# A change to a kernel

A Trainium2 kernel in raw Bass. Each change is traced through the code before it is run; then its result is given, and at the end why.

## The inputs

The reference program's inputs, by name, type and shape:

~~~text
x: float32 [32, 64, 128]
ctx_1024: float32 [32, 1601, 128]
mask_BxS2_ik0: int32 [32, 1601]
mask_1x1xSxS2_bk1: bool [1, 1, 64, 1601]
mask_BxSxS2_bk1: bool [32, 64, 1601]
L0_xattn_Wq: float32 [128, 128]
L0_xattn_bq: float32 [128]
L0_xattn_Wk: float32 [128, 128]
L0_xattn_bk: float32 [128]
L0_xattn_Wv: float32 [128, 128]
L0_xattn_bv: float32 [128]
L0_attn_W_to: float32 [64, 128]
L0_attn_log_decay: float32 [32]
L0_attn_frequencies: float32 [32]
L0_attn_W_from: float32 [128, 64]
L0_attn_ln1_g: float32 [128]
L0_attn_ln1_b: float32 [128]
L0_attn_ln3_g: float32 [128]
L0_attn_ln3_b: float32 [128]
L0_attn_W_ffn1: float32 [512, 128]
L0_attn_b_ffn1: float32 [512]
L0_attn_W_ffn2: float32 [128, 512]
L0_attn_b_ffn2: float32 [128]
L0_ffn_Wg: float32 [128, 16]
L0_ffn_w1: float32 [16, 128, 512]
L0_ffn_w2: float32 [16, 512, 128]
L1_xattn_Wq: float32 [128, 128]
L1_attn_W_attn: float32 [128, 256]
L1_attn_b_attn: float32 [256]
L1_attn_W_k2: float32 [128, 128]
L1_attn_b_k2: float32 [128]
L1_attn_W_proj: float32 [128, 128]
L1_attn_b_proj: float32 [128]
L1_ffn_uzman_embeddings: float32 [8, 128]
L1_ffn_W1: float32 [8, 128, 512]
L1_ffn_b1: float32 [8, 512]
L1_ffn_W2: float32 [8, 512, 128]
L1_ffn_b2: float32 [8, 128]
L1_ffn_onbellek_durumu: float32 [8]
L2_xattn_W_q: float32 [128, 128]
L2_xattn_W_k: float32 [128, 128]
L2_xattn_W_v: float32 [128, 128]
L2_xattn_W_o: float32 [128, 128]
L2_attn_W_in: float32 [512, 128]
L2_attn_conv_w: float32 [256, 1, 4]
L2_attn_conv_b: float32 [256]
L2_attn_W_x: float32 [96, 256]
L2_attn_W_dt: float32 [256, 64]
L2_attn_b_dt: float32 [256]
L2_attn_log_A: float32 [256, 16]
L2_attn_D_param: float32 [256]
L2_attn_W_out: float32 [128, 256]
L2_attn_ln_w: float32 [128]
L2_attn_ln_b: float32 [128]
L2_ffn_W_base: float32 [128, 128]
L2_ffn_b_base: float32 [128]
L2_ffn_Wd1: float32 [8, 128, 32]
L2_ffn_bd1: float32 [8, 32]
L2_ffn_Wd2: float32 [8, 32, 128]
L2_ffn_bd2: float32 [8, 128]
L2_ffn_Wa_down: float32 [8, 128, 64]
L2_ffn_ba_down: float32 [8, 64]
L2_ffn_Wa_up: float32 [8, 64, 128]
L2_ffn_ba_up: float32 [8, 128]
L3_xattn_Wq: float32 [128, 128]
L3_xattn_bq: float32 [128]
L3_xattn_Wk: float32 [128, 128]
L3_xattn_bk: float32 [128]
L3_xattn_Wv: float32 [128, 128]
L3_xattn_bv: float32 [128]
L3_attn_w_qkv: float32 [384, 128]
L3_attn_w_out: float32 [128, 128]
L3_ffn_w_gate: float32 [352, 128]
L3_ffn_w_up: float32 [352, 128]
L3_ffn_w_down: float32 [128, 352]
~~~

## The kernel

This version passes the check below. Parts that the changes do not touch are left out, as marked.

~~~python
from contextlib import ExitStack
import numpy as np
import concourse.bass as bass
from concourse import mybir
F32 = mybir.dt.float32
BF16 = mybir.dt.bfloat16
I32 = mybir.dt.int32
U32 = mybir.dt.uint32
U8 = mybir.dt.uint8
ALU = mybir.AluOpType
ACT = mybir.ActivationFunctionType
AX = mybir.AxisListType
P = 128
B, S, D = 32, 64, 128
TOK = B * S
NT = TOK // P
KEYS = 1601
KC = -(-KEYS // P)
KREST = KEYS - (KC - 1) * P
SPANS = [(k, min(512, KEYS - k)) for k in range(0, KEYS, 512)]
H, DH = 16, 8
EPS = 1e-5
OUT = -2.0 ** 100
class Steps:
    def __init__(self, sem, *parts):
        self.sem, self.where, self.order, self.next = sem, {}, [], 0
        base = 0
        for times, names, *copies in parts:
            for i, n in enumerate(names):
                assert n not in self.where, n
                self.where[n] = (base + i + 1, len(names))
            self.order += names * times
            base += times * len(names)
    def at(self, name, t=0):
        first, per = self.where[name]
        return self.sem, t * per + first
    def before(self, name, t, rounds=1):
        first, per = self.where[name]
        assert first - rounds * per >= 1, name
        return self.sem, t * per + (first - rounds * per)
    def did(self, name):
        assert self.order[self.next] == name, (self.order[self.next], name)
        self.next += 1
        return self.sem
class RoundSteps(Steps):
    def __init__(self, sem, names, body):
        super().__init__(sem, (1, names), (1, body))
        self.body, self.start = body, len(names)
    def inc(self, name):
        skipped = 0
        while self.order[self.next] != name:
            assert self.next >= self.start, (self.order[self.next], name)
            skipped += 1
            self.advance()
        self.advance()
        return self.sem, 1 + skipped
    def advance(self):
        self.next = self.next + 1 if self.next + 1 < len(self.order) else self.start
    def did(self, name):
        sem, amount = self.inc(name)
        assert amount == 1, name
        return sem
class Core:
    def __init__(self, nc, ctx, a):
        self.nc, self.a = nc, a
        self.sb = lambda name, shape, dt=F32: ctx.enter_context(nc.sbuf_tensor(name, shape, dt))
        self.x = self.sb("x", [P, NT, D])
        self.xn = self.sb("xn", [P, NT, D])
        self.xnT = self.sb("xnT", [P, TOK])
        self.ident = self.sb("ident", [P, P])
        self.eps = self.sb("eps", [P, 1])
        self.ahead = self.sb("ahead", [P, 1])
# ... lines 73 to 79 left out
class Stage:
    def __init__(self, core, name):
        self.core, self.nc, self.name, self.ctx = core, core.nc, name, ExitStack()
# ... lines 83 to 86 left out
    def sb(self, name, shape, dt=F32):
        return self.ctx.enter_context(self.nc.sbuf_tensor(f"{self.name}_{name}", shape, dt))
    def ps(self, name, shape):
        return self.ctx.enter_context(self.nc.psum_tensor(f"{self.name}_ps_{name}", shape, F32))
    def sem(self, name):
        return self.ctx.enter_context(self.nc.semaphore(f"{self.name}_{name}"))
    def block(self):
        return self.ctx.enter_context(self.nc.Block())
class Norm:
    def __init__(self, c, tag="ln", x=None, xn=None, xnT=None, gain=None, bias=None, turned=True, of=None):
        self.x, self.xn = (c.x, c.xn) if x is None else (x, xn)
        self.xnT = c.xnT if xnT is None else xnT
        self.tag, self.gain, self.bias, self.turned, self.of = tag, gain, bias, turned, of
        name = lambda n: f"{tag}_{n}"
        self.V = [name(n) for n in LN_STEPS_V + ["T2"] * turned]
        self.A = [name(n) for n in LN_STEPS_A if turned or n[0] != "T"]
        self.P = [name(f"PT{i}") for i in range(4 if turned else 0)]
LN_STEPS_V = [n for i in range(5) for n in [f"stats{i}", f"aggregate{i}"] * (i < 4) + [f"{n}{i - 1}" for n in ("rstd", "shift", "xn")] * (i > 0)]
LN_STEPS_A = ["std0", "std1", "xn0", "std2", "T0", "xn1", "std3", "T1", "xn2", "xn3", "T3"]
# ... lines 106 to 114 stand in the diff
            dve.wait_ge(*A.at(f"{n.of}_xn{i}"))
        for j in range(4 * i, 4 * i + 4):
            last = nc.vector.bn_stats(c.stats[:, j, :], n.x[:, j, :])
        last.then_inc(V.did(f"{g}_stats{i}"), 1)
        dve.wait_ge(*V.at(f"{g}_stats{i}"))
        for j in range(4 * i, 4 * i + 4):
            last = nc.vector.bn_aggr(c.mean_var[:, j, :], c.stats[:, j, :])
        last.then_inc(V.did(f"{g}_aggregate{i}"), 1)
    def normalised(i):
        at = slice(4 * i, 4 * i + 4)
        dve.wait_ge(*A.at(f"{g}_std{i}"))
        nc.vector.reciprocal(c.rstd[:, at], c.std[:, at]).then_inc(V.did(f"{g}_rstd{i}"), 1)
        dve.wait_ge(*V.at(f"{g}_rstd{i}"))
        nc.vector.scalar_tensor_tensor(out=c.shift[:, at], in0=c.mean_var[:, at, 0], scalar=-1.0, in1=c.rstd[:, at],
                                       op0=ALU.mult, op1=ALU.mult).then_inc(V.did(f"{g}_shift{i}"), 1)
        for j in (4 * i, 4 * i + 1):
# ... lines 131 to 136 stand in the diff
            measured(i + 1)
        normalised(i)
    if n.turned:
        dve.wait_ge(*PE.at(f"{g}_PT2"))
        dst = n.xnT[:, 512 * 2:512 * 2 + 512]
        if n.gain is None:
            nc.vector.tensor_copy(dst, tp[0]).then_inc(V.did(f"{g}_T2"), 1)
        else:
            nc.vector.tensor_scalar(dst, tp[0], n.gain, n.bias, ALU.mult, ALU.add).then_inc(V.did(f"{g}_T2"), 1)
def ln_scalar(c, act, V, A, PE, tp, n=None, between=None):
    nc, n = c.nc, n or Norm(c)
    g, between = n.tag, between or {}
    def deviation(i):
        act.wait_ge(*V.at(f"{g}_aggregate{i}"))
        nc.scalar.activation(c.std[:, 4 * i:4 * i + 4], c.mean_var[:, 4 * i:4 * i + 4, 1], ACT.Sqrt, bias=c.eps[:, 0:1])\
            .then_inc(A.did(f"{g}_std{i}"), 1)
    def normalised(i):
        act.wait_ge(*V.at(f"{g}_shift{i}"))
        for j in (4 * i + 2, 4 * i + 3):
            last = nc.scalar.activation(n.xn[:, j, :], n.x[:, j, :], ACT.Identity, bias=c.shift[:, j:j + 1], scale=c.rstd[:, j:j + 1])
        last.then_inc(A.did(f"{g}_xn{i}"), 1)
        if f"xn{i}" in between:
            between[f"xn{i}"]()
    def copied(i):
        act.wait_ge(*PE.at(f"{g}_PT{i}"))
        dst = n.xnT[:, 512 * i:512 * i + 512]
        if n.gain is None:
            nc.scalar.copy(dst, tp[i % 2]).then_inc(A.did(f"{g}_T{i}"), 1)
        else:
            nc.scalar.activation(dst, tp[i % 2], ACT.Identity, bias=n.bias, scale=n.gain).then_inc(A.did(f"{g}_T{i}"), 1)
        if f"T{i}" in between:
            between[f"T{i}"]()
    if g == "ln":
        nc.scalar.activation(c.ahead[:, :], c.eps[:, :], ACT.Sqrt)
    deviation(0)
    deviation(1)
    normalised(0)
    deviation(2)
    if n.turned:
        copied(0)
    normalised(1)
    deviation(3)
    if n.turned:
        copied(1)
    normalised(2)
    normalised(3)
    if n.turned:
        copied(3)
def ln_tensor(c, pe, V, A, PE, tp, n=None, between=None):
# ... lines 186 to 200 left out
def start(c):
    with Stage(c, "start") as s:
        nc, a = c.nc, c.a
        loaded, eps_set = s.sem("loaded"), s.sem("eps_set")
        block = s.block()
        @block.sync
        def _(sp):
            sp.dma_start(c.x[:, :, :], a["x"].rearrange("(t p) d -> p t d", p=P)).then_inc(loaded, 16)
            sp.dma_start(c.ident[:, :], a["c_ident"]).then_inc(loaded, 16)
# ... lines 210 to 222 left out
def cross_attention(c, name, mask_name, mask_rows):
    NG = len(SPANS)
    wide = [w for _, w in SPANS]
    indicated = mask_rows != 1
    UNITS = ["T00", "T10", "T01", "T11", "T02", "T12", "T03", "T13", "p0", "p1", "p2", "p3"]
    with Stage(c, name) as s:
# ... lines 229 to 233 left out
        out_ = s.sb("out_keys", [P, 3, KEYS], BF16)
# ... lines 235 to 255 left out
        v_round = lambda r: ([f"T1{g}_{r}" for g in (0, 1, 2)] * (r < NT) + (["T13_0", "qbk", "xbv"] if r == 0 else []) +
# ... lines 257 to 271 left out
        V = Steps(s.sem("vector_steps"), (1, LN_V + [f"q{i}" for i in range(4)] + [n for r in range(NT + 2) for n in v_round(r)]))
        A = Steps(s.sem("scalar_steps"), (1, LN_A + [n for r in range(NT + 2) for n in a_round(r)]))
        PE = Steps(s.sem("tensor_steps"), (1, LN_P + [f"q{i}" for i in range(4)] + [n for r in range(NT + 2) for n in p_round(r)]))
        tp = [turn[:, i, :] for i in (0, 1)]
# ... lines 276 to 349 left out
        def _(pe):
# ... lines 351 to 423 left out
            for r in range(1, NT + 2):
                scoring, using, finishing = r < NT, r <= NT, r >= 2
# ... lines 426 to 458 left out
        def _(dve):
# ... lines 460 to 465 left out
            def masked(r, g):
# ... lines 467 to 476 left out
                nc.vector.tensor_tensor_reduce(out=sc[:, r % 2, at], in0=scores[:, (4 * r + g) % 3, 0:wide[g]], in1=out_[:, r % 3, at],
                                               scale=1.0, scalar=3 * OUT, op0=ALU.add, op1=ALU.max, accum_out=gmx[:, g:g + 1])\
# ... lines 479 to 484 left out
            for r in range(NT + 2):
                scoring, using, finishing = r < NT, 1 <= r <= NT, r >= 2
# ... lines 487 to 554 left out
def causal_cross_attention(c, name):
    with Stage(c, name) as s:
        nc, a = c.nc, c.a
        G = NT // 4
# ... lines 559 to 568 left out
        loaded = s.sem("loaded")
        V = Steps(s.sem("vector_steps"), (1, LN_V + ["keysT2", "keysT3", "max0", "neg0", "max1", "neg1"] +
                                          [f"{n}{g}" for g in range(G) for n in ["rinv", "oT"] + ["next_max", "next_neg"] * (g < 2) + ["x"]]))
        A = Steps(s.sem("scalar_steps"), (1, ["ident_b"] + LN_A[0:8] + ["square", "mask_b"] + LN_A[8:9] + ["keysT0"] + LN_A[9:10] +
                                          ["keysT1"] + LN_A[10:11] +
                                          ["qk0", "qk1", "exp0", "qk2", "probsT0", "exp1", "qk3", "probsT1", "exp2", "probsT2", "exp3",
                                           "probsT3"]))
        PE = Steps(s.sem("tensor_steps"), (1, LN_P[0:2] + ["square", "keysT0", "keysT1"] + LN_P[2:3] + ["keysT2", "keysT3"] + LN_P[3:4] +
                                           ["qk0", "qk1", "scores0", "qk2", "scores1", "qk3", "probsT0", "oT0", "scores2", "out0", "probsT1", "oT1",
                                            "scores3", "out1", "probsT2", "oT2", "out2", "probsT3", "oT3", "out3"]))
        maxed = lambda g: V.at(f"max{g}" if g < 2 else f"next_max{g - 2}")
        negated = lambda g: V.at(f"neg{g}" if g < 2 else f"next_neg{g - 2}")
        tp = [turn[:, i, :] for i in (0, 1)]
# ... lines 582 to 585 left out
        def _(sp):
            sp.dma_start(w[:, :], a[f"{name}_Wq"]).then_inc(loaded, 16)
            for b in (0, 1):
                src = a["ctx"].rearrange("(t b) k d -> b k t d", b=2)[b, 0:S, :, :]
# ... lines 590 to 637 left out
            def result(g):
                pe.wait_ge(*V.at(f"oT{g}"))
                if g >= 1:
                    pe.wait_ge(*V.at(f"x{g - 1}"))
                for i in range(4):
                    last = nc.tensor.matmul(pout[:, P * i:P * i + P], oT[:, g % 2, i, :], wT[:, :], start=True, stop=True)
                last.then_inc(PE.did(f"out{g}"), 1)
# ... lines 645 to 739 left out
def of(tag, *names):
    return [f"{tag}_{n}" for n in names]
def self_attention(c, name):
    G = NT // 4
# ... lines 744 to 761 left out
        straight, turned = ({n: [s.sb(f"{m}_{n}{u}", [P, 512]) for u in (0, 1)] for n in "kq"} for m in ("straight", "turned"))
# ... lines 763 to 765 left out
        loaded, filled, cleared = s.sem("loaded"), s.sem("filled"), s.sem("cleared")
        added = {n: s.sem(f"{n}_added") for n in "kq"}
        V = Steps(s.sem("vector_steps"), (1, LN_V))
        A = Steps(s.sem("scalar_steps"), (1, LN_A))
        PE = Steps(s.sem("tensor_steps"), (1, LN_P))
        tp = [h.turn[:, 0, :], h.turn[:, 1, :]]
        eight = lambda m: m.rearrange("p (b q) -> p b q", q=S)
        wide = lambda m: m[:, :].unsqueeze(1).broadcast_to([P, 8, S])
# ... lines 774 to 928 left out
    G = NT // 4
# ... lines 930 to 951 left out
        causal, strict, gate = s.sb("causal", [P, S]), s.sb("strict", [P, S]), s.sb("gate", [P, 1])
# ... lines 953 to 959 left out
        loaded, prepared, filled, biased = s.sem("loaded"), s.sem("prepared"), s.sem("filled"), s.sem("biased")
        v_made, e_made, y_made, y2_made, total_made = (s.sem(n) for n in ("v_made", "e_made", "y_made", "y2_made", "total_made"))
        V = Steps(s.sem("vector_steps"), (1, LN_V))
        A = Steps(s.sem("scalar_steps"), (1, LN_A))
        PE = Steps(s.sem("tensor_steps"), (1, LN_P))
        tp = [h.turn[:, 0, :], h.turn[:, 1, :]]
# ... lines 966 to 1163 left out
        w1, b1 = s.sb("w1", [P, 4 * D]), s.sb("b1", [P, 4])
        w2, b2 = s.sb("w2", [P, 4, D]), s.sb("b2", [P, D])
# ... lines 1166 to 1176 left out
        h, hT = s.sb("h", [P, NT, D]), s.sb("hT", [P, TOK])
# ... lines 1178 to 1182 left out
        step = s.ps("step", [P, 4, 512])
        big = s.ps("big", [P, 2, 512])
        angles, gains, loaded = s.sem("angles"), s.sem("gains"), s.sem("loaded")
        n1 = Norm(c, turned=False)
        n2 = Norm(c, "in", c.xn, h, hT, cols[:, 0:1], cols[:, 1:2], of="ln")
        n3 = Norm(c, "ff", x2, h, hT, cols[:, 2:3], cols[:, 3:4])
        V = Steps(s.sem("vector_steps"),
                  (1, ["z0", "rot"] + n1.V + n2.V + [f"u{i}" for i in range(4)] +
                   ["decay", "half2", "cosine", "part0", "part1", "factor0", "factor1", "rot0", "rot1", "rot_u", "rot_z"]),
                  (S, ["clip"]), (1, ["x2_0", "x2_1", "x2_2", "x2_3"] + n3.V + ["b2s", "x2b", "xb"]), (4, ["x"]))
        A = Steps(s.sem("scalar_steps"), (1, n1.A + n2.A + ["omega", "tilt", "sine", "half"] + n3.A),
                  (4, [f"g{i}" for i in range(4)]))
        PE = Steps(s.sem("tensor_steps"), (1, n2.P + [f"u{i}" for i in range(4)] + ["inputs"]), (S, ["step"]),
                   (1, ["from0", "from1", "from2", "from3"] + n3.P),
                   (1, [f"h{i}_{k}" for i in (0, 1) for k in range(4)] + ["out0"] + [f"h2_{k}" for k in range(4)] + ["out1"] +
                    [f"h3_{k}" for k in range(4)] + ["out2", "out3"]))
        tp = [turn[:, i, :] for i in (0, 1)]
# ... lines 1200 to 1251 left out
            def hidden(i):
                pe.wait_ge(*(V.at("ff_T2") if i == 2 else A.at(f"ff_T{i}")))
                for k in range(4):
                    if i >= 1:
                        pe.wait_ge(*A.at(f"g{k}", i - 1))
                    nc.tensor.matmul(step[:, k, :], w1[:, P * k:P * k + P], hT[:, 512 * i:512 * i + 512], start=True, stop=True)\
                        .then_inc(PE.did(f"h{i}_{k}"), 1)
# ... lines 1259 to 1346 left out
def capacity_experts(c, name):
    E, CAP, F = 16, TOK // 16, 512
    FC = F // P
# ... lines 1350 to 1355 left out
        mx, total, gate = s.sb("mx", [P, NT]), s.sb("total", [P, NT]), s.sb("gate", [P, NT])
# ... lines 1357 to 1363 left out
        base, near, far = s.sb("base", [P, NT]), s.sb("near", [P, NT]), s.sb("far", [P, NT])
# ... lines 1365 to 1370 left out
        hT = s.sb("hT", [P, 2, FC, P])
# ... lines 1372 to 1377 left out
        loaded, zeroed, sent = s.sem("loaded"), s.sem("zeroed"), s.sem("sent")
# ... lines 1379 to 1382 left out
        V = Steps(s.sem("vector_steps"),
                  (1, LN_V + ["zero", "ones", "logits", "mx", "less", "total", "gate"] + [f"top{i}" for i in range(NT)] +
                   [f"topi{i}" for i in range(NT)] + ["best", "hot", "sums"] +
                   [f"{w}{k}" for k in scans for w in ("head", "tail")] + ["place0", "place", "mine", "loc", "valid", "base", "near",
                    "far1", "far", "to", "near1", "near2", "frm", "weight", "sT0", "sT2"]),
                  (1, [f"out{e}" for e in range(E)] + [f"x{t}" for t in range(NT)]))
# ... lines 1389 to 1561 left out
def routed_experts(c, name):
    E, F = 8, 512
    FC = F // P
    with Stage(c, name) as s:
# ... lines 1566 to 1594 left out
        BLOCKS, AHEAD = 4 * E, 3
# ... lines 1596 to 1789 left out
def selective_scan_layer(c, name):
    N, R, HALF, TH, TK = 16, 64, 2, 2, 1024
    TILES = TK // P
    K = TH * N
    DT_MIN, DT_MAX = 0.001, 0.1
    with Stage(c, name) as s:
# ... lines 1796 to 2073 left out
        def _(act):
# ... lines 2075 to 2105 left out
            def decay(k, hf):
# ... lines 2107 to 2109 left out
                nc.scalar.activation(seq(da[:, k % 2, hf, :])[:, :, 1:S], seq(half(dt, hf, th))[:, :, 1:S], ACT.Exp,
                                     scale=na[:, hf, n:n + 1]).then_inc(A.did(f"da{k}_{hf}"), 1)
# ... lines 2112 to 2136 left out
def chosen_adapters(c, name):
    E, HID, R = 8, 32, 64
    with Stage(c, name) as s:
# ... lines 2140 to 2191 left out
        def _(pe):
# ... lines 2193 to 2196 left out
            def hidden(i, k):
                if i >= 1:
                    pe.wait_ge(*A.at(f"hid{i - 1}_{k}"))
                nc.tensor.matmul(ps[:, k, :], wd1[:, P * k:P * k + P], c.xnT[:, 512 * i:512 * i + 512], start=True, stop=True)\
                    .then_inc(PE.did(f"hid{i}_{k}"), 1)
# ... lines 2202 to 2236 left out
            def up(i):
# ... lines 2238 to 2240 left out
                for j in range(4):
                    part = slice(P * j, P * j + P)
                    dst = ps[:, 6 + i % 2, part]
# ... lines 2244 to 2254 left out
        def _(dve):
# ... lines 2256 to 2258 left out
            nc.vector.tensor_scalar(negative[:, :], c.ident[:, :], -1.0, None, ALU.mult).then_inc(V.did("negative"), 1)
            dve.wait_ge(*V.at("ln_xn3"))
            dve.wait_ge(*A.at("ln_xn3"))
# ... lines 2262 to 2265 left out
            def summed(i, e):
                dve.wait_ge(*A.at(f"sq{i}_{e}"))
                nc.vector.tensor_reduce(loss[:, e, 8 * i:8 * i + 8], seq(sq[:, e % 4, :]), AX.X, ALU.add).then_inc(V.did(f"loss{i}_{e}"), 1)
# ... lines 2269 to 2284 left out
            nc.vector.tensor_reduce(least[:, :], full[:, :, :].rearrange("p e b -> p b e"), AX.X, ALU.min).then_inc(V.did("least"), 1)
# ... lines 2286 to 2291 left out
            nc.vector.tensor_reduce(most[:, :], vote[:, :, :].rearrange("p e b -> p b e"), AX.X, ALU.max).then_inc(V.did("most"), 1)
# ... lines 2293 to 2302 left out
            nc.vector.tensor_reduce(hot8[:, :], own[:, :, :].rearrange("p e b -> p b e"), AX.X, ALU.add).then_inc(V.did("hot8"), 1)
            dve.wait_ge(*V.at("hot8"))
            def finished(i):
                dve.wait_ge(*PE.at(f"out{i}"))
                xs = c.x[:, 4 * i:4 * i + 4, :].rearrange("p i d -> p (i d)")
                nc.vector.tensor_tensor(xs, ps[:, 6 + i % 2, :], xs, ALU.add).then_inc(V.did(f"x{i}"), 1)
# ... lines 2309 to 2322 left out
        def _(act):
            ln_scalar(c, act, V, A, PE, tp)
            act.wait_ge(loaded, 192)
            def hidden(i, k):
                act.wait_ge(*PE.at(f"hid{i}_{k}"))
                if i >= 2:
                    act.wait_ge(*PE.at(f"rec{i - 2}_{4 * k + 3}"))
                nc.scalar.activation(hid[:, i % 2, k, :], ps[:, k, :], ACT.Relu, bias=bd1[:, k:k + 1]).then_inc(A.did(f"hid{i}_{k}"), 1)
            def square(i, e):
                n = tested.index((i, e)) - 4
# ... lines 2333 to 2337 left out
                else:
                    act.wait_ge(*V.at(f"diff{i}_{e}"))
                    nc.scalar.activation(sq[:, e % 4, :], diff[:, tested.index((i, e)) // 2 % 2, :], ACT.Square).then_inc(A.did(f"sq{i}_{e}"), 1)
            hidden(0, 0)
            hidden(0, 1)
            for i, e in pairs:
                square(i, e + 1)
                square(i, e)
                if e % 4 == 2 and i < 3:
                    hidden(i + 1, e // 4)
            for i in range(4):
                for k in range(4):
                    act.wait_ge(*PE.at(f"ad{i}_{k}"))
                    if i >= 2:
# ... lines 2352 to 2410 stand in the diff
        wguT = s.sb("wguT", [P, 2, IP])
# ... lines 2412 to 2437 stand in the diff
                for k in range(IC):
                    last = nc.tensor.transpose(ps[:, m, P * k:P * k + P], w[:, IP * m + P * k:IP * m + P * k + P], c.ident[:, :])
                last.then_inc(PE.did(n), 1)
            for k in range(IC):
# ... lines 2442 to 2488 stand in the diff
            nc.vector.tensor_copy(wguT[:, 0, :], ps[:, 0, 0:IP]).then_inc(V.did("wgT"), 1)
# ... lines 2490 to 2557 stand in the diff
    LEAD = 18
    HELD = 7
    FIRST, LAST = -LEAD, ROUND * (B - 1) + ROUND + 10
    BUNDLES = ROUND * B
    AHEAD = -LEAD - ROUND
# ... lines 2563 to 2568 left out
    with Stage(c, name) as s:
# ... lines 2570 to 2596 left out
        V = Steps(s.sem("vector_steps"), (1, LN_V + ["q0", "shift", "shift_rest"]))
        A = Steps(s.sem("scalar_steps"), (1, LN_A + ["q1", "q2", "q3", "capT"]))
        PE = Steps(s.sem("tensor_steps"), (1, LN_P[0:3] + ["q0"] + LN_P[3:4] + ["q1", "q2", "q3", "capT"]))
# ... lines 2600 to 2642 left out
        def _(sp):
            sp.dma_start(wk[:, :], a[f"{name}_wk"]).then_inc(ctx_in[0], 16)
            sp.dma_start(wq[:, :], a[f"{name}_wq"]).then_inc(ctx_in[0], 16)
            sp.dma_start(ctxT[:, 0, :], c.turned[0, :, :]).then_inc(ctx_in[0], 16)
# ... lines 2647 to 2653 left out
            for n in range(1, B):
# ... lines 2655 to 2657 left out
                sp.dma_start(ctxT[:, u, :], c.turned[n, :, :]).then_inc(ctx_in[u], 16)
        @block.gpsimd
        def _(pool):
# ... lines 2661 to 2665 left out
            nc.gpsimd.tensor_copy(ident_b[:, :], c.ident[:, :]).then_inc(filled, 1)
# ... lines 2667 to 2684 left out
        def _(pe):
# ... lines 2686 to 2783 left out
            def prepare(unit):
# ... lines 2785 to 2793 left out
                if kind == "V":
                    for j in range(4 * m, 4 * m + part[m]):
                        to = P * (j - 4 * m)
                        for k in range(0, chunk[j], 32):
                            wide = min(32, chunk[j] - k)
# ... lines 2799 to 2822 left out
            for b in range(FIRST, LAST):
                now, then = of_bundle(b), of_bundle(b + LEAD)
# ... lines 2825 to 2855 left out
        def _(dve):
# ... lines 2857 to 2895 left out
            def own_values(n):
                turned = prep[:, 0:256].rearrange("p (k j) -> p k j", j=32)
# ... lines 2898 to 2911 left out
            for b in range(FIRST, LAST):
                then = of_bundle(b + LEAD)
# ... lines 2914 to 3108 left out
def kept_cross_attention(c, name, mask_name, ahead, ahead_name):
    NG = len(SPANS)
    wide = [w for _, w in SPANS]
# ... lines 3112 to 3114 left out
    with Stage(c, name) as s:
# ... lines 3116 to 3120 left out
        out_ = s.sb("out_keys", [P, 3, KEYS], BF16)
# ... lines 3122 to 3136 left out
        v_round = lambda r: ([f"T10_{r}"] * (r < NT) + ["qbk", "xbv"] * (r == 0) + [f"max_{r - 1}"] * (1 <= r <= NT) + [f"oT_{r - 3}"] * (r >= 3) +
# ... lines 3138 to 3192 left out
        def _(pe):
# ... lines 3194 to 3253 left out
            for r in range(NT + 3):
                scoring, mixing, finishing = r < NT, 2 <= r < NT + 2, r >= 3
# ... lines 3256 to 3283 left out
        def _(dve):
# ... lines 3285 to 3290 left out
            def masked(r, g):
# ... lines 3292 to 3300 left out
                nc.vector.tensor_tensor_reduce(out=sc[:, r % 2, at], in0=scores[:, (NG * r + g) % 3, 0:wide[g]], in1=out_[:, r % 3, at],
                                               scale=1.0, scalar=3 * OUT, op0=ALU.add, op1=ALU.max, accum_out=gmx[:, g:g + 1])\
# ... lines 3303 to 3312 left out
            for r in range(NT + 3):
                scored, mixing, finishing = 1 <= r <= NT, 2 <= r < NT + 2, r >= 3
                if 1 <= r < NT:
                    copy_context(r)
                if scored:
                    dve.wait_ge(*V.at(f"s3_{r - 1}"))
                    nc.vector.tensor_reduce(mx[:, :], gmx[:, :], AX.X, ALU.max).then_inc(V.did(f"max_{r - 1}"), 1)
# ... lines 3320 to 3334 left out
                if finishing:
                    dve.wait_ge(*PE.at(f"out_{r - 3}"))
                    nc.vector.tensor_tensor(c.x[:, r - 3, :], small[:, P:2 * P], c.x[:, r - 3, :], ALU.add).then_inc(V.did(f"x_{r - 3}"), 1)
                quantised_ahead(c, dve, ahead, r)
                if mixing:
                    nc.vector.reciprocal(rinv[:, :], rows[:, (r - 2) % 3:(r - 2) % 3 + 1]).then_inc(V.did(f"rinv_{r - 2}"), 1)
# ... lines 3341 to 3347 left out
        def _(act):
            ln_scalar(c, act, V, A, PE, tp)
            for r in range(NT + 2):
# ... lines 3351 to 3357 left out
                if r >= 2:
                    for g in (0, 1, 2):
                        act.wait_ge(*PE.at(f"p{g}_{r - 2}"))
                        nc.scalar.copy(probsT[:, 4 * g:4 * g + 4, :].rearrange("p j q -> p (j q)"), bank(f"p{g}_{r - 2}"))\
                            .then_inc(A.did(f"p{g}_{r - 2}"), 1)
                if 1 <= r <= NT:
# ... lines 3364 to 3418 stand in the diff
        c.turned = nc.dram_tensor("context_turned", (B, P, KEYS), F32).ap()
        start(c)
        cross_attention(c, "L0_xattn", "mask_keys", 1)
        spectral_layer(c, "L0_attn")
        capacity_experts(c, "L0_ffn")
        causal_cross_attention(c, "L1_xattn")
# ... lines 3425 to 3429 left out
        with Stage(c, "L3_ffn_ahead") as s:
            ahead = WeightsAhead(s, 2 * 384 + 352)
            kept_cross_attention(c, "L3_xattn", "mask_pairs", ahead, "L3_ffn")
            self_attention(c, "L3_attn")
            quantised_ffn(c, "L3_ffn", ahead)
        finish(c)
def constants():
# ... lines 3437 to 3441 left out
    return {
        "c_heads": (p[:, None] % 32 // DH == np.arange(4)).astype(f),
        "c_sixteen_heads": (p[:, None] // DH == np.arange(H)).astype(f),
# ... lines 3445 to 3538 left out
~~~

## The check

Each version is built for the chip and then run in the instruction-level simulator with its race detector on. The run must end, and the outputs must be finite and agree with the reference within bounds. A version can fail by a data race, a semaphore race, a deadlock, NaN or inf, wrong values, a read of memory that it has not written, or a refusal by the build. The simulator fills memory that was never written with NaN and refuses most reads of bytes that still belong to an earlier tile. The race detector takes semaphore waits and drains, with what follows from them, as order. Queue order serves between TensorE's matmuls and transposes, except in the row-tile case below; on another engine it does not order a compute instruction's write after an earlier compute instruction's read, whatever the distance. It also counts as data races, when nothing orders them, two engines on one PSUM bank and 32-partition quadrant, reads included; two matmuls from different row tiles of one tiling mode into one bank and quadrant; and two Pool instructions in which different Q7 cores both read or both write the same 16 partitions, the cores being counted from each operand's start partition. A wait on an engine's compute instruction covers its earlier compute instructions. Most reads of SBUF or PSUM bytes last written under another tensor's name are refused, padding included.

## Change 1, to the kernel above

~~~diff
--- before.py
+++ after.py
@@ -106,9 +106,9 @@
 LN_V = ["ln_" + n for n in LN_STEPS_V + ["T2"]]
 LN_A = ["ln_" + n for n in LN_STEPS_A]
 LN_P = ["ln_PT0", "ln_PT1", "ln_PT2", "ln_PT3"]
-def ln_vector(c, dve, V, A, PE, tp, n=None):
+def ln_vector(c, dve, V, A, PE, tp, n=None, between=None):
     nc, n = c.nc, n or Norm(c)
-    g = n.tag
+    g, between = n.tag, between or {}
     def measured(i):
         if n.of:
             dve.wait_ge(*V.at(f"{n.of}_xn{i}"))
@@ -131,6 +131,8 @@
             last = nc.vector.tensor_scalar(n.xn[:, j, :], n.x[:, j, :], c.mean_var[:, j, 0:1], c.rstd[:, j:j + 1],
                                            ALU.subtract, ALU.mult)
         last.then_inc(V.did(f"{g}_xn{i}"), 1)
+        if f"xn{i}" in between:
+            between[f"xn{i}"]()
     measured(0)
     for i in range(4):
         if i < 3:
@@ -2352,59 +2354,43 @@
                         act.wait_ge(*V.at(f"adm{i - 2}_{k}"))
                     nc.scalar.activation(ad[:, i % 2, k, :], ps[:, k, :], ACT.Relu, bias=bad[:, k:k + 1]).then_inc(A.did(f"ad{i}_{k}"), 1)
 BLK = 16
-Q_V = ["amax", "scale", "rscale", "ay", "a7", "a6", "a5", "b4", "b3", "b2", "b1", "q", "signed", "out"]
-Q_A = ["abs", "sign"]
+QUANT = ["amax", "scale", "rscale", "y", "sum", "round", "out"]
 class Quant:
     def __init__(self, s, tag, n):
         self.n = n
         self.scale, self.rscale = s.sb(f"{tag}_scale", [P, n]), s.sb(f"{tag}_rscale", [P, n])
-        self.ay, self.sign = (s.sb(f"{tag}_{k}", [P, n * BLK]) for k in ("ay", "sign"))
-        self.a, self.b = s.sb(f"{tag}_a", [P, n * BLK]), s.sb(f"{tag}_b", [P, n * BLK])
-def quant_vector(c, dve, q, V, A, tag, t, src, dst):
+        self.y, self.far = s.sb(f"{tag}_y", [P, n * BLK]), s.sb(f"{tag}_far", [P, n * BLK])
+BELOW = 1.0 - 2.0 ** -22
+NEAR = 1.25
+FAR = 2.0 ** 22 - 2.0 ** 12
+def quant_vector(c, q, step, src, dst):
     nc = c.nc
     blocks = lambda m: m.rearrange("p (n k) -> p n k", k=BLK)
     wide = lambda m: m[:, :].unsqueeze(2).broadcast_to([P, q.n, BLK])
-    step = lambda n: (V.did(f"{tag}_{n}"), 1)
-    def then(n):
-        dve.wait_ge(*V.at(f"{tag}_{n}", t))
-    nc.vector.tensor_reduce(q.scale[:, :], blocks(src), AX.X, ALU.max, apply_absolute_value=True).then_inc(*step("amax"))
-    then("amax")
-    nc.vector.tensor_scalar(q.scale[:, :], q.scale[:, :], 1.0 / 6.0, 1e-12, ALU.mult, ALU.max).then_inc(*step("scale"))
-    then("scale")
-    nc.vector.reciprocal(q.rscale[:, :], q.scale[:, :]).then_inc(*step("rscale"))
-    then("rscale")
-    dve.wait_ge(*A.at(f"{tag}_abs", t))
-    nc.vector.tensor_tensor(blocks(q.ay[:, :]), blocks(q.ay[:, :]), wide(q.rscale), ALU.mult).then_inc(*step("ay"))
-    then("ay")
-    nc.vector.tensor_scalar(q.a[:, :], q.ay[:, :], 5.0, 2.0, ALU.is_gt, ALU.mult).then_inc(*step("a7"))
-    then("a7")
-    nc.vector.scalar_tensor_tensor(out=q.a[:, :], in0=q.ay[:, :], scalar=3.5, in1=q.a[:, :], op0=ALU.is_gt, op1=ALU.add)\
-        .then_inc(*step("a6"))
-    then("a6")
-    nc.vector.scalar_tensor_tensor(out=q.a[:, :], in0=q.ay[:, :], scalar=2.5, in1=q.a[:, :], op0=ALU.is_gt, op1=ALU.add)\
-        .then_inc(*step("a5"))
-    nc.vector.tensor_scalar(q.b[:, :], q.ay[:, :], 1.75, None, ALU.is_gt).then_inc(*step("b4"))
-    for n, middle in (("b3", 1.25), ("b2", 0.75), ("b1", 0.25)):
-        then(f"b{int(n[1]) + 1}")
-        nc.vector.scalar_tensor_tensor(out=q.b[:, :], in0=q.ay[:, :], scalar=middle, in1=q.b[:, :], op0=ALU.is_gt,
-                                       op1=ALU.add).then_inc(*step(n))
-    then("b1")
-    nc.vector.scalar_tensor_tensor(out=q.a[:, :], in0=q.b[:, :], scalar=0.5, in1=q.a[:, :], op0=ALU.mult, op1=ALU.add)\
-        .then_inc(*step("q"))
-    then("q")
-    dve.wait_ge(*A.at(f"{tag}_sign", t))
-    nc.vector.tensor_tensor(q.a[:, :], q.a[:, :], q.sign[:, :], ALU.mult).then_inc(*step("signed"))
-    then("signed")
-    nc.vector.tensor_tensor(blocks(dst), blocks(q.a[:, :]), wide(q.scale), ALU.mult).then_inc(*step("out"))
-def quant_scalar(c, act, q, A, tag, src):
-    c.nc.scalar.activation(q.ay[:, :], src, ACT.Abs).then_inc(A.did(f"{tag}_abs"), 1)
-    c.nc.scalar.activation(q.sign[:, :], src, ACT.Sign).then_inc(A.did(f"{tag}_sign"), 1)
+    if step == "amax":
+        return nc.vector.tensor_reduce(q.scale[:, :], blocks(src), AX.X, ALU.max, apply_absolute_value=True)
+    if step == "scale":
+        return nc.vector.tensor_scalar(q.scale[:, :], q.scale[:, :], 1.0 / 6.0, 1e-12, ALU.mult, ALU.max)
+    if step == "rscale":
+        return nc.vector.reciprocal(q.rscale[:, :], q.scale[:, :])
+    if step == "y":
+        return nc.vector.scalar_tensor_tensor(out=blocks(q.y[:, :]), in0=blocks(src), scalar=BELOW, in1=wide(q.rscale),
+                                              op0=ALU.mult, op1=ALU.mult)
+    if step == "sum":
+        return nc.vector.scalar_tensor_tensor(out=q.y[:, :], in0=q.far[:, :], scalar=NEAR * FAR, in1=q.y[:, :], op0=ALU.max, op1=ALU.add)
+    if step == "round":
+        return nc.vector.scalar_tensor_tensor(out=q.y[:, :], in0=q.far[:, :], scalar=NEAR * FAR, in1=q.y[:, :], op0=ALU.max,
+                                              op1=ALU.subtract)
+    return nc.vector.scalar_tensor_tensor(out=blocks(dst), in0=blocks(q.y[:, :]), scalar=-1.0, in1=wide(q.scale), op0=ALU.mult, op1=ALU.mult)
+def quant_scalar(c, q):
+    return c.nc.scalar.activation(q.far[:, :], q.y[:, :], ACT.Abs, scale=FAR)
 def quantised_ffn(c, name, ahead):
     I = 352
     IC = -(-I // P)
     IP = IC * P
     rest = I - (IC - 1) * P
     wide_ = [P, P, rest]
+    G = NT // 4
     with Stage(c, name) as s:
         nc, a = c.nc, c.a
         w = ahead.w
@@ -2412,26 +2398,33 @@
         wdT = s.sb("wdT", [P, IC, D])
         xq = s.sb("xq", [P, NT, D])
         xqT = s.sb("xqT", [P, TOK])
-        qx, qh = Quant(s, "qx", TOK // BLK), Quant(s, "qh", 4 * I // BLK)
-        xg = s.sb("xg", [P, 512])
+        qx, qh = Quant(s, "qx", 512 // BLK), Quant(s, "qh", 4 * I // BLK)
         gate = s.sb("gate", [P, 4, I])
-        hh, hq = s.sb("hh", [P, 4, I]), s.sb("hq", [P, 4, I])
+        hh, hq = s.sb("hh", [P, 2, 4, I]), s.sb("hq", [P, 4, I])
         hT = s.sb("hT", [P, IC, 512])
         ps = s.ps("all", [P, 8, 512])
-        V = RoundSteps(s.sem("vector_steps"), ["wgT", "wdT"] + Norm(c, turned=False).V + of("x", *Q_V) + ["xT0", "xT2"],
-                       of("h", *Q_V) + ["h0", "h1", "hT0", "hT2", "h2", "x", "h3"])
-        A = RoundSteps(s.sem("scalar_steps"), ["wuT"] + Norm(c, turned=False).A + of("x", *Q_A) + ["xT1", "xT3"],
-                       of("h", *Q_A) + ["xg", "silu0", "silu1", "hT1", "silu2", "silu3"])
-        PE = RoundSteps(s.sem("tensor_steps"), ["wgT", "wuT", "wdT"] + [f"xT{i}" for i in range(4)],
-                        ["gu0", "gu1"] + [f"hT{k}" for k in range(IC)] + ["gu2", "out", "gu3"])
         n1 = Norm(c, turned=False)
-        flat = lambda m: m[:, :, :].rearrange("p i k -> p (i k)")
+        cut = n1.V.index("ln_xn0") + 1
+        def v_round(r):
+            H, X, h = 1 <= r <= G, r < G - 1, r < G
+            return ([f"hamax_{r - 1}"] * H + [f"xamax_{r + 1}"] * X + [f"hscale_{r - 1}"] * H + [f"xscale_{r + 1}"] * X +
+                    [f"hrscale_{r - 1}"] * H + [f"xrscale_{r + 1}"] * X + [f"hy_{r - 1}"] * H + [f"xy_{r + 1}"] * X +
+                    [f"x_{r - 2}"] * (r >= 2) + [f"h0_{r}", f"h1_{r}"] * h +
+                    [f"hsum_{r - 1}"] * H + [f"xsum_{r + 1}"] * X + [f"h2_{r}"] * h + [f"hround_{r - 1}"] * H + [f"xround_{r + 1}"] * X +
+                    [f"h3_{r}"] * h + [f"xout_{r + 1}"] * X + [f"hout_{r - 1}"] * H)
+        V = Steps(s.sem("vector_steps"), (1, ["wgT", "wdT"] + n1.V[0:cut] + [f"x{n}_0" for n in QUANT] + n1.V[cut:] +
+                                          [n for r in range(G + 2) for n in v_round(r)]))
+        A = Steps(s.sem("scalar_steps"), (1, ["wuT"] + n1.A[0:n1.A.index("ln_xn0") + 1] + ["xfar_0"] + n1.A[n1.A.index("ln_xn0") + 1:] +
+                                          ["xT_0", "silu0_0", "silu1_0"] +
+                                          [n for r in range(G + 1) for n in [f"hfar_{r - 1}"] * (r >= 1) + [f"xfar_{r + 1}"] * (r < G - 1) +
+                                           [f"silu2_{r}", f"silu3_{r}"] * (r < G) + [f"xT_{r + 1}"] * (r < G - 1) +
+                                           [f"hT{k}_{r - 1}" for k in range(IC)] * (r >= 1) + [f"silu0_{r + 1}", f"silu1_{r + 1}"] * (r < G - 1)]))
+        PE = Steps(s.sem("tensor_steps"), (1, ["wgT", "wuT", "wdT", "xT_0", "gu0_0", "gu1_0"] +
+                                           [n for r in range(G + 1) for n in [f"gu2_{r}", f"gu3_{r}"] * (r < G) + [f"xT_{r + 1}"] * (r < G - 1) +
+                                            [f"hT{k}_{r - 1}" for k in range(IC)] * (r >= 1) + [f"gu0_{r + 1}", f"gu1_{r + 1}"] * (r < G - 1) +
+                                            [f"out_{r - 1}"] * (r >= 1)]))
+        flat = lambda m: m.rearrange("p i k -> p (i k)")
         block = s.block()
-        def rounds(engine, body):
-            body(0, None, False, True)
-            for g in range(0, 3):
-                body(g + 1, g, True, True)
-            body(4, 3, True, False)
         @block.tensor
         def _(pe):
             for m, n in ((0, "wgT"), (1, "wuT")):
@@ -2442,47 +2435,60 @@
                 last = nc.tensor.transpose(ps[0:wide_[k], 2, P * k:P * k + P], w[:, 2 * IP + P * k:2 * IP + P * k + wide_[k]],
                                            c.ident[:, :])
             last.then_inc(PE.did("wdT"), 1)
-            pe.wait_ge(*V.at("x_out"))
-            for i in range(4):
-                if i >= 2:
-                    pe.wait_ge(*(A if i % 2 else V).at(f"xT{i - 2}"))
+            def turn_tokens(g):
+                if g >= 3:
+                    pe.wait_ge(*V.at(f"x_{g - 3}"))
+                pe.wait_ge(*V.at(f"xout_{g}"))
                 for j in range(4):
-                    last = nc.tensor.transpose(ps[:, 6 + i % 2, P * j:P * j + P], xq[:, 4 * i + j, :], c.ident[:, :])
-                last.then_inc(PE.did(f"xT{i}"), 1)
-            def body(r, g, finishing, beginning):
-                def products(j):
-                    if not beginning:
-                        return
-                    if j == 0:
-                        pe.wait_ge(*A.at("xg", r))
-                    if j >= 2:
-                        pe.wait_ge(*V.at(f"h{j - 2}", r))
-                    elif finishing:
-                        pe.wait_ge(*V.at(f"h{j + 2}", r - 1))
-                    for m in (0, 1):
-                        last = nc.tensor.matmul(ps[:, 2 * m + j % 2, 0:I], xg[:, P * j:P * j + P], wguT[:, m, 0:I],
-                                                start=True, stop=True)
-                    last.then_inc(*PE.inc(f"gu{j}"))
-                products(0)
-                products(1)
-                if finishing:
-                    pe.wait_ge(*V.at("h_out", r))
+                    last = nc.tensor.transpose(ps[:, 7, P * j:P * j + P], xq[:, 4 * g + j, :], c.ident[:, :])
+                last.then_inc(PE.did(f"xT_{g}"), 1)
+            def products(g, j):
+                if j >= 2:
+                    pe.wait_ge(*V.at(f"h{j - 2}_{g}"))
+                else:
+                    pe.wait_ge(*A.at(f"xT_{g}"))
+                    if g > 0:
+                        pe.wait_ge(*V.at(f"h{j + 2}_{g - 1}"))
+                    else:
+                        pe.wait_ge(*V.at("wdT"))
+                for m in (0, 1):
+                    last = nc.tensor.matmul(ps[:, 2 * m + j % 2, 0:I], xqT[:, 512 * g + P * j:512 * g + P * j + P], wguT[:, m, 0:I],
+                                            start=True, stop=True)
+                last.then_inc(PE.did(f"gu{j}_{g}"), 1)
+            def turn_hidden(g):
+                pe.wait_ge(*V.at(f"hout_{g}"))
+                for k in range(IC):
+                    if g > 0:
+                        pe.wait_ge(*A.at(f"hT{k}_{g - 1}"))
+                    for j in range(4):
+                        last = nc.tensor.transpose(ps[0:wide_[k], 4 + k, P * j:P * j + P], hq[:, j, P * k:P * k + wide_[k]],
+                                                   c.ident[:, :])
+                    last.then_inc(PE.did(f"hT{k}_{g}"), 1)
+            def result(g):
+                if g > 0:
+                    pe.wait_ge(*V.at(f"x_{g - 1}"))
+                pe.wait_ge(*A.at(f"hT{IC - 1}_{g}"))
+                for j in range(4):
                     for k in range(IC):
-                        for j in range(4):
-                            last = nc.tensor.transpose(ps[0:wide_[k], 4 + k, P * j:P * j + P], hq[:, j, P * k:P * k + wide_[k]],
-                                                       c.ident[:, :])
-                        last.then_inc(*PE.inc(f"hT{k}"))
-                products(2)
-                if finishing:
-                    pe.wait_ge(*A.at("hT1", r))
-                    pe.wait_ge(*V.at("hT2", r))
-                    for j in range(4):
-                        for k in range(IC):
-                            last = nc.tensor.matmul(ps[:, 7, P * j:P * j + P], hT[0:wide_[k], k, P * j:P * j + P],
-                                                    wdT[0:wide_[k], k, :], start=(k == 0), stop=(k == IC - 1))
-                    last.then_inc(*PE.inc("out"))
-                products(3)
-            rounds(pe, body)
+                        last = nc.tensor.matmul(ps[:, 7, P * j:P * j + P], hT[0:wide_[k], k, P * j:P * j + P],
+                                                wdT[0:wide_[k], k, :], start=(k == 0), stop=(k == IC - 1))
+                last.then_inc(PE.did(f"out_{g}"), 1)
+            turn_tokens(0)
+            products(0, 0)
+            products(0, 1)
+            for r in range(G + 1):
+                if r < G:
+                    products(r, 2)
+                    products(r, 3)
+                if r < G - 1:
+                    turn_tokens(r + 1)
+                if r >= 1:
+                    turn_hidden(r - 1)
+                if r < G - 1:
+                    products(r + 1, 0)
+                    products(r + 1, 1)
+                if r >= 1:
+                    result(r - 1)
         @block.vector
         def _(dve):
             dve.wait_ge(*PE.at("wgT"))
@@ -2490,68 +2496,88 @@
             dve.wait_ge(*PE.at("wdT"))
             nc.vector.tensor_copy(wdT[:, 0:2, :].rearrange("p k d -> p (k d)"), ps[:, 2, 0:2 * P])
             nc.vector.tensor_copy(wdT[0:rest, 2, :], ps[0:rest, 2, 2 * P:3 * P]).then_inc(V.did("wdT"), 1)
-            ln_vector(c, dve, V, A, PE, None, n1)
-            dve.wait_ge(*V.at("ln_xn3"))
-            dve.wait_ge(*A.at("ln_xn3"))
-            quant_vector(c, dve, qx, V, A, "x", 0, flat(c.xn), flat(xq))
-            for i in (0, 2):
-                dve.wait_ge(*PE.at(f"xT{i}"))
-                nc.vector.tensor_copy(xqT[:, 512 * i:512 * i + 512], ps[:, 6, :]).then_inc(V.did(f"xT{i}"), 1)
-            def body(r, g, finishing, beginning):
-                def product(j):
-                    if beginning:
-                        dve.wait_ge(*A.at(f"silu{j}", r))
-                        nc.vector.tensor_tensor(hh[:, j, :], gate[:, j, :], ps[:, 2 + j % 2, 0:I], ALU.mult).then_inc(*V.inc(f"h{j}"))
-                if finishing:
-                    dve.wait_ge(*V.at("h3", r - 1))
-                    quant_vector(c, dve, qh, V, A, "h", r, flat(hh), flat(hq))
-                product(0)
-                product(1)
-                if finishing:
-                    for k in (0, 2):
-                        dve.wait_ge(*PE.at(f"hT{k}", r))
-                        nc.vector.tensor_copy(hT[0:wide_[k], k, :], ps[0:wide_[k], 4 + k, :]).then_inc(*V.inc(f"hT{k}"))
-                product(2)
-                if finishing:
-                    dve.wait_ge(*PE.at("out", r))
-                    xs = c.x[:, bass.ds(4 * g, 4), :].rearrange("p i d -> p (i d)")
-                    nc.vector.tensor_tensor(xs, ps[:, 7, :], xs, ALU.add).then_inc(*V.inc("x"))
-                product(3)
-            rounds(dve, body)
+            def tokens(step, g):
+                if step == "amax":
+                    dve.wait_ge(*A.at(f"ln_xn{g}"))
+                    dve.wait_ge(*V.at(f"xout_{g - 1}") if g > 0 else V.at("ln_xn0"))
+                else:
+                    dve.wait_ge(*V.at(f"x{QUANT[QUANT.index(step) - 1]}_{g}"))
+                if step == "sum":
+                    dve.wait_ge(*A.at(f"xfar_{g}"))
+                quant_vector(c, qx, step, flat(c.xn[:, 4 * g:4 * g + 4, :]), flat(xq[:, 4 * g:4 * g + 4, :])).then_inc(V.did(f"x{step}_{g}"), 1)
+            def hidden(step, g):
+                if step == "amax":
+                    dve.wait_ge(*V.at(f"h3_{g}"))
+                    if g > 0:
+                        dve.wait_ge(*V.at(f"hout_{g - 1}"))
+                else:
+                    dve.wait_ge(*V.at(f"h{QUANT[QUANT.index(step) - 1]}_{g}"))
+                if step == "sum":
+                    dve.wait_ge(*A.at(f"hfar_{g}"))
+                if step == "out" and g > 0:
+                    dve.wait_ge(*PE.at(f"hT{IC - 1}_{g - 1}"))
+                quant_vector(c, qh, step, flat(hh[:, g % 2, :, :]), flat(hq[:, :, :])).then_inc(V.did(f"h{step}_{g}"), 1)
+            def product(g, j):
+                dve.wait_ge(*A.at(f"silu{j}_{g}"))
+                nc.vector.tensor_tensor(hh[:, g % 2, j, :], gate[:, j, :], ps[:, 2 + j % 2, 0:I], ALU.mult).then_inc(V.did(f"h{j}_{g}"), 1)
+            def first_tokens():
+                for step in QUANT:
+                    tokens(step, 0)
+            ln_vector(c, dve, V, A, PE, None, n1, between={"xn0": first_tokens})
+            for r in range(G + 2):
+                quantising, ahead_, hidden_ = 1 <= r <= G, r < G - 1, r < G
+                for step, after in (("amax", ()), ("scale", ()), ("rscale", ()), ("y", (0, 1)), ("sum", (2,)), ("round", (3,))):
+                    if quantising:
+                        hidden(step, r - 1)
+                    if ahead_:
+                        tokens(step, r + 1)
+                    if step == "y" and r >= 2:
+                        dve.wait_ge(*PE.at(f"out_{r - 2}"))
+                        xs = c.x[:, 4 * (r - 2):4 * (r - 2) + 4, :].rearrange("p i d -> p (i d)")
+                        nc.vector.tensor_tensor(xs, ps[:, 7, :], xs, ALU.add).then_inc(V.did(f"x_{r - 2}"), 1)
+                    for j in after if hidden_ else ():
+                        product(r, j)
+                if ahead_:
+                    tokens("out", r + 1)
+                if quantising:
+                    hidden("out", r - 1)
         @block.scalar
         def _(act):
             act.wait_ge(*PE.at("wuT"))
             nc.scalar.copy(wguT[:, 1, :], ps[:, 1, 0:IP]).then_inc(A.did("wuT"), 1)
-            ln_scalar(c, act, V, A, PE, None, n1)
-            act.wait_ge(*V.at("ln_xn3"))
-            act.wait_ge(*A.at("ln_xn3"))
-            quant_scalar(c, act, qx, A, "x", flat(c.xn))
-            for i in (1, 3):
-                act.wait_ge(*PE.at(f"xT{i}"))
-                nc.scalar.copy(xqT[:, 512 * i:512 * i + 512], ps[:, 7, :]).then_inc(A.did(f"xT{i}"), 1)
-            act.wait_ge(*V.at("xT2"))
-            act.wait_ge(*A.at("xT3"))
-            def body(r, g, finishing, beginning):
-                def silu(j):
-                    if beginning:
-                        act.wait_ge(*PE.at(f"gu{j}", r))
-                        nc.scalar.activation(gate[:, j, :], ps[:, j % 2, 0:I], ACT.Silu).then_inc(*A.inc(f"silu{j}"))
-                if finishing:
-                    act.wait_ge(*V.at("h3", r - 1))
-                    nc.scalar.activation(qh.ay[:, :], flat(hh), ACT.Abs).then_inc(*A.inc("h_abs"))
-                    nc.scalar.activation(qh.sign[:, :], flat(hh), ACT.Sign).then_inc(*A.inc("h_sign"))
-                if beginning:
-                    if finishing:
-                        act.wait_ge(*PE.at("gu3", r - 1))
-                    nc.scalar.copy(xg[:, :], xqT[:, bass.ds(512 * r, 512)]).then_inc(*A.inc("xg"))
-                silu(0)
-                silu(1)
-                if finishing:
-                    act.wait_ge(*PE.at("hT1", r))
-                    nc.scalar.copy(hT[:, 1, :], ps[:, 5, :]).then_inc(*A.inc("hT1"))
-                silu(2)
-                silu(3)
-            rounds(act, body)
+            def far_tokens(g):
+                act.wait_ge(*V.at(f"xy_{g}"))
+                quant_scalar(c, qx).then_inc(A.did(f"xfar_{g}"), 1)
+            ln_scalar(c, act, V, A, PE, None, n1, between={"xn0": lambda: far_tokens(0)})
+            def copy_tokens(g):
+                act.wait_ge(*PE.at(f"xT_{g}"))
+                nc.scalar.copy(xqT[:, 512 * g:512 * g + 512], ps[:, 7, :]).then_inc(A.did(f"xT_{g}"), 1)
+            def silu(g, j):
+                act.wait_ge(*PE.at(f"gu{j}_{g}"))
+                nc.scalar.activation(gate[:, j, :], ps[:, j % 2, 0:I], ACT.Silu).then_inc(A.did(f"silu{j}_{g}"), 1)
+            copy_tokens(0)
+            silu(0, 0)
+            silu(0, 1)
+            for r in range(G + 1):
+                if r >= 1:
+                    act.wait_ge(*V.at(f"hy_{r - 1}"))
+                    quant_scalar(c, qh).then_inc(A.did(f"hfar_{r - 1}"), 1)
+                if r < G - 1:
+                    far_tokens(r + 1)
+                if r < G:
+                    silu(r, 2)
+                    silu(r, 3)
+                if r < G - 1:
+                    copy_tokens(r + 1)
+                if r >= 1:
+                    for k in range(IC):
+                        act.wait_ge(*PE.at(f"hT{k}_{r - 1}"))
+                        if k == 0 and r >= 2:
+                            act.wait_ge(*PE.at(f"out_{r - 2}"))
+                        nc.scalar.copy(hT[0:wide_[k], k, :], ps[0:wide_[k], 4 + k, :]).then_inc(A.did(f"hT{k}_{r - 1}"), 1)
+                if r < G - 1:
+                    silu(r + 1, 0)
+                    silu(r + 1, 1)
 def many_head_cross_attention(c, name):
     PAIRS, GROUPS = H // 2, 4
     ROUND = 14
@@ -3364,55 +3390,26 @@
                     act.wait_ge(*V.at(f"bias_{r - 1}"))
                     nc.scalar.activation(sc[:, (r - 1) % 2, :], sc[:, (r - 1) % 2, :], ACT.Exp, bias=bias[:, 0:1], scale=1.0,
                                          accum_out=rows[:, (r - 1) % 3:(r - 1) % 3 + 1]).then_inc(A.did(f"exp_{r - 1}"), 1)
-                if r == FIRST_AHEAD + 1:
-                    act.wait_ge(ahead.loaded, 16)
-                    nc.scalar.activation(ahead.q.ay[:, :], ahead.w[:, :], ACT.Abs).then_inc(ahead.signed, 1)
-                    nc.scalar.activation(ahead.q.sign[:, :], ahead.w[:, :], ACT.Sign).then_inc(ahead.signed, 1)
+                if r == FIRST_AHEAD + QUANT.index("y") + 1:
+                    act.wait_ge(ahead.steps, QUANT.index("y") + 1)
+                    quant_scalar(c, ahead.q).then_inc(ahead.far, 1)
 class WeightsAhead:
     def __init__(self, s, columns):
         self.w = s.sb("w", [P, columns])
         self.q = Quant(s, "qw", columns // BLK)
-        self.loaded, self.steps, self.signed = s.sem("w_loaded"), s.sem("w_steps"), s.sem("w_signed")
+        self.loaded, self.steps, self.far = s.sem("w_loaded"), s.sem("w_steps"), s.sem("w_far")
 FIRST_AHEAD = 3
 def quantised_ahead(c, dve, h, r):
-    nc, q, step = c.nc, h.q, r - FIRST_AHEAD
-    blocks = lambda m: m.rearrange("p (n k) -> p n k", k=BLK)
-    wide = lambda m: m[:, :].unsqueeze(2).broadcast_to([P, q.n, BLK])
-    if step < 0 or step > 12:
+    step = r - FIRST_AHEAD
+    if step < 0 or step >= len(QUANT):
         return
     if step == 0:
         dve.wait_ge(h.loaded, 16)
-        nc.vector.tensor_reduce(q.scale[:, :], blocks(h.w[:, :]), AX.X, ALU.max, apply_absolute_value=True).then_inc(h.steps, 1)
-        return
-    dve.wait_ge(h.steps, step)
-    if step == 1:
-        nc.vector.tensor_scalar(q.scale[:, :], q.scale[:, :], 1.0 / 6.0, 1e-12, ALU.mult, ALU.max).then_inc(h.steps, 1)
-    elif step == 2:
-        nc.vector.reciprocal(q.rscale[:, :], q.scale[:, :]).then_inc(h.steps, 1)
-    elif step == 3:
-        dve.wait_ge(h.signed, 1)
-        nc.vector.tensor_tensor(blocks(q.ay[:, :]), blocks(q.ay[:, :]), wide(q.rscale), ALU.mult).then_inc(h.steps, 1)
-    elif step == 4:
-        nc.vector.tensor_scalar(q.a[:, :], q.ay[:, :], 5.0, 2.0, ALU.is_gt, ALU.mult)
-        nc.vector.tensor_scalar(q.b[:, :], q.ay[:, :], 1.75, None, ALU.is_gt).then_inc(h.steps, 1)
-    elif step == 5:
-        nc.vector.scalar_tensor_tensor(out=q.a[:, :], in0=q.ay[:, :], scalar=3.5, in1=q.a[:, :], op0=ALU.is_gt, op1=ALU.add)\
-            .then_inc(h.steps, 1)
-    elif step == 6:
-        nc.vector.scalar_tensor_tensor(out=q.a[:, :], in0=q.ay[:, :], scalar=2.5, in1=q.a[:, :], op0=ALU.is_gt, op1=ALU.add)\
-            .then_inc(h.steps, 1)
-    elif step <= 9:
-        middle = (1.25, 0.75, 0.25)[step - 7]
-        nc.vector.scalar_tensor_tensor(out=q.b[:, :], in0=q.ay[:, :], scalar=middle, in1=q.b[:, :], op0=ALU.is_gt, op1=ALU.add)\
-            .then_inc(h.steps, 1)
-    elif step == 10:
-        nc.vector.scalar_tensor_tensor(out=q.a[:, :], in0=q.b[:, :], scalar=0.5, in1=q.a[:, :], op0=ALU.mult, op1=ALU.add)\
-            .then_inc(h.steps, 1)
-    elif step == 11:
-        dve.wait_ge(h.signed, 2)
-        nc.vector.tensor_tensor(q.a[:, :], q.a[:, :], q.sign[:, :], ALU.mult).then_inc(h.steps, 1)
     else:
-        nc.vector.tensor_tensor(blocks(h.w[:, :]), blocks(q.a[:, :]), wide(q.scale), ALU.mult).then_inc(h.steps, 1)
+        dve.wait_ge(h.steps, step)
+    if QUANT[step] == "sum":
+        dve.wait_ge(h.far, 1)
+    quant_vector(c, h.q, QUANT[step], h.w[:, :], h.w[:, :]).then_inc(h.steps, 1)
 def build(nc, a):
     with ExitStack() as ctx:
         c = Core(nc, ctx, a)
~~~

### Trace

1. Hunks, in order.
- `ln_vector` gains a `between` hook after `ln_xn{i}`.
- `Quant` drops `ay/sign/a/b` for `y/far`. `quant_vector` becomes one instruction per call and `quant_scalar` a single Abs with scale FAR.
- `quantised_ffn`: `qx` shrinks to 512 columns, `xg` goes, `hh` gets two slots, RoundSteps becomes Steps, and all three engine bodies are rewritten over banks 0-3 (gate/up), 4-6 (hT), 7 (xT and out).
- `kept_cross_attention` and `quantised_ahead`: 13 steps become 7, and semaphore `signed` becomes `far`.

2. Space. `qx` had four arrays of 2048 floats and now has two of 512. `xg` (512) goes and `hh` grows by 1408 floats. The sum falls.

3. Rounding arithmetic. M = max(FAR·|y|, 1.25·FAR), and 1.25·4190208 = 5237760 is exact in fp32. For |y| below about 2.002, M lies in [2^22, 2^23), spacing 0.5. Up to about 4.004 the spacing is 1, above it 2. `sum` stores M+y rounded, `round` stores M-(M+y) = -q, and `out` multiplies by -1 and scale, giving q·scale. Values: 1.75·BELOW gives 1.5, 2.5·BELOW gives 2, 3.5·BELOW gives 3, 5·BELOW gives 4, 5.999999 gives 6. These match the old strict `is_gt` middles 0.25 to 5. Does a binade crossing hurt? Only when M is within about 4 of 2^24 with positive y can M+y tie to a result of 5, a window about one fp32 step wide. That is negligible within bounds.

4. Operand legality. `blocks(...)` with `wide(...)` is three dimensions, all SBUF from partition 0. `flat(hh[:, g % 2, :, :])` merges contiguous [4,352] to 1408 = 88·16. `flat(c.xn[:, 4g:4g+4, :])` merges to 512. An ACTIVATE takes an immediate scale by the Trainium skill's ScalarE page. Nothing is misplaced.

5. V order against the list. ln_vector issues stats0, aggregate0, stats1, aggregate1, rstd0, shift0, xn0, then the hook. The list is cut after `ln_xn0` and inserts seven `x…_0`. Round r: h/x amax, scale, rscale, y, then `x_{r-2}`, h0, h1, sum, h2, round, h3, `xout`, `hout`. The code's loop gives the same; at r=5 only `x_3` remains, as listed. `did` asserts hold.

6. A order: xn0, `xfar_0`, std2 and so on, then xT_0, silu0_0, silu1_0; per round hfar, xfar, silu2, silu3, xT, hT0-2, silu0, silu1. The code matches. PE: gu2, gu3, xT, hT, gu0, gu1, out; it matches too.

7. Tokens reading xn. `amax` for g=1 waits `A ln_xn1` and `V xout_0`, but `xout_0` precedes `ln_xn1` on V. Is the DVE half of xn[4:8] unordered? The Vector page says the drain does not make a same-engine read safe. However normalised(3) runs `dve.wait_ge(*V.at(f"{g}_rstd{i}"))` for rstd3, whose position follows xn1 and xn2, so both are covered. For g=3, `xout_2` follows `ln_xn3`. Ordered by those waits.

8. Quant buffers. `sum` overwrites `q.y` after waiting for far, so Abs has finished reading. `xfar_{g+1}` waits `xy_{g+1}`, later than `xround_g`, so `far` is free. `amax` waits the previous `out`, freeing scale and y. The h chain has the same waits through `hout_{g-1}` and `hfar_g`.

9. hh and hq. Round r writes slot r%2 while the chain reads (r-1)%2. h0_2 rewrites slot 0, last read by `hy_0` in round 1; the wait on `hrscale_1` before `hy_1` in round 2 covers it. `hout_g` waits PE `hT2_{g-1}` before rewriting hq, and the transposes wait `hout_g`.

10. gate. silu0_{g+1} waits gu0_{g+1}, which waited `h2_g`, later than h0_g. silu2_g waits gu2_g, which waited `h0_g`, later than h2_{g-1}. Both reads precede the overwrite.

11. Banks 0-3. gu0_0 writes banks 0 and 2 after `V wdT` and `A xT_0`; gu1_0 writes 1 and 3, with `wuT` earlier on A. gu2_g waits h0_g, which waited silu0_g, so neither ACT nor DVE is still on banks 0 and 2. gu0_{g+1} waits h2_g, and gu1_{g+1} waits h3_g. No bank is shared.

12. Bank 7. xT_1 and xT_2 follow A xT_0 and A xT_1, taken by products. out_0 (r=1) follows products(2,0), which waited A xT_2. xT_3 (r=2) waits x_0. out_1 follows A xT_3 and waits x_0; out_2 waits x_1; out_3 waits x_2. Banks 4-6: `turn_hidden(g)` waits A hT{k}_{g-1}. SBUF hT: ACT's k=0 copy waits `out_{r-2}`, and `result` waits hT2_g.

13. c.x. x_0 at r=2 comes after `A ln_xn3` was taken by xamax_3, so no norm read of x remains. Removed whole-norm waits `ln_xn3` are replaced by these.

14. Deadlock by hand. r=0: xy_1, then h0_0 (silu0_0 done); ACT takes xfar_1, then silu2_0 after gu2_0 after h0_0; xout_1, xT_1, gu0_1, silu0_1. r=1: hy_0, xy_2, h0_1, hfar_0, hsum_0, …, xout_2 and hout_0; PE xT_2, hT_0, gu0_2, gu1_2, out_0. ACT copies xT_2 then hT_0, the order PE issues them. r=2: x_0 needs out_0, already ahead; xT_3 needs x_0. r=4: x_2 needs out_2, hT_3 needs hout_3; r=5: x_3 needs out_3. Startup: ACT reaches xfar_0 after std1 and xn0, whose V inputs precede the hook. All progress.

15. Weights ahead. y is step 3, at r=6; ACT's Abs at r=7 waits `ahead.steps` for 4; `sum` at r=7 waits far 1. `steps` is raised only by DVE one at a time, each after waiting the last, so no semaphore race. Seven steps end at r=9, inside NT+3. Could DVE at r=7 wait for an ACT point needing later DVE work? ACT is past exp_6, which needs `bias_6` and the p_5 copies. The lines placing bias, masked and PE scores are left out, so this cannot be closed; DVE has already taken `out_4` there. Leaf reads of w in the FFN lie in a later block.

16. Weighing. No fault appears on the printed lines. The riskiest new access is xamax_1 reading DVE's part of xn, closed by the rstd3 wait; the residual doubt is the tighter `far` handshake at r=7 against unseen lines. The forecast is that the version passes.

Verdict before the run: it passes the check (chance of passing: 83 in 100).

### Result

The version passed the check.

## Why change 1 passed

A near version failed with a data race:

~~~text
RaceCondition: Single-core race (core 0)
WRITE(L3_ffn_qx_scale) without proper synchronization with prior op READ(L3_ffn_qx_scale) which is DVE instruction #6174, but this WRITE is only synchronized with DVE instructions through #6173.
[cut]
~~~

From that version to this one:

~~~diff
--- before.py
+++ after.py
@@ -2500,5 +2500,5 @@
                 if step == "amax":
                     dve.wait_ge(*A.at(f"ln_xn{g}"))
-                    dve.wait_ge(*V.at(f"ln_xn{g}"))
+                    dve.wait_ge(*V.at(f"xout_{g - 1}") if g > 0 else V.at("ln_xn0"))
                 else:
                     dve.wait_ge(*V.at(f"x{QUANT[QUANT.index(step) - 1]}_{g}"))
@@ -2509,4 +2509,6 @@
                 if step == "amax":
                     dve.wait_ge(*V.at(f"h3_{g}"))
+                    if g > 0:
+                        dve.wait_ge(*V.at(f"hout_{g - 1}"))
                 else:
                     dve.wait_ge(*V.at(f"h{QUANT[QUANT.index(step) - 1]}_{g}"))
~~~

The likeliest place to break is reuse of `q.scale`. Token `amax` rewrites it, and the previous group's `out` reads it through `wide(q.scale)`. The line that orders them is `dve.wait_ge(*V.at(f"xout_{g - 1}") if g > 0 else V.at("ln_xn0"))`.

The near version waited for `ln_xn{g}` there, which comes before `xout_{g-1}` for g = 2. Round 0 ends with `h3_0`, `xout_1`. Round 1 opens with `hamax_0`, which waits for `h3_0`, and then `xamax_2`. The read, #6174, is thus likely `xout_1`, and #6173 `h3_0`: exactly one instruction short. Group 1 was covered by the norm's wait on `rstd3`, which comes after `xout_0`.

The hidden chain had the same gap. `hamax_1` waited only for `h3_1`, while `hout_0` comes after it in round 1. `dve.wait_ge(*V.at(f"hout_{g - 1}"))` closes that. Adding only one of the two waits was not run.

The deciding rule is the stated check: on an engine other than TensorE, queue order does not order a write after an earlier read. The message shows the rule applied to two DVE instructions.

On a chip. No chip run of this version is shown, and a pass in the simulator leaves that open.

The trace in hindsight. The forecast was right. Step 8 decided it: "`amax` waits the previous `out`, freeing scale and y", and the same for the h chain.

Step 3 is false in "a window about one fp32 step wide": the window is empty. Near 4.004 a stored y is a multiple of 2^-21, and the last values below the crossing give M = 2^24 - 4 and 2^24 - 2, while the next gives 2^24. A result of 5 would need 2^24 - 3 or 2^24 - 1. The crossing at 2^23 is harmless in the same way: the stored y there give M = 2^23 - 2, 2^23 - 1 and 2^23, and each yields 2.

Step 16 names `xamax_1` reading xn as riskiest; the failing place was the write of scale, likely by `xamax_2`.

Step 15 left the `far` handshake open on left-out lines; the pass settles that for the simulator.

To carry over. When single-buffered scratch is reused by interleaved chains on VectorE, check for each group after the first that its first write waits for the previous group's last reader, and compare that reader's place in the step list with the step actually waited for.
